# A change to a kernel

A Trainium2 kernel in raw Bass. Each change is traced through the code before it is run; then its result is given, and at the end why.

## The inputs

From the reference program:

~~~python
kernel_name = 'mk_decoder_preln_d1_seqx_r4_9b3c09'
~~~

The reference program's inputs, by name, type and shape:

~~~text
x: float32 [8, 512, 256]
ctx_768: float32 [8, 1601, 192]
mask_BxS2_bk0: bool [8, 1601]
L0_attn_Wq: float32 [256, 256]
L0_attn_bq: float32 [256]
L0_attn_Wk: float32 [256, 256]
L0_attn_bk: float32 [256]
L0_attn_Wv: float32 [256, 256]
L0_attn_bv: float32 [256]
L0_attn_Wm: float32 [256, 256]
L0_attn_bm: float32 [256]
L0_xattn_ln_x_g: float32 [192]
L0_xattn_ln_x_b: float32 [192]
L0_xattn_ln_l_g: float32 [256]
L0_xattn_ln_l_b: float32 [256]
L0_xattn_qn_g: float32 [64]
L0_xattn_kn_g: float32 [64]
L0_xattn_Wq: float32 [256, 256]
L0_xattn_Wkv: float32 [512, 192]
L0_xattn_Wlkv: float32 [512, 256]
L0_xattn_Wo: float32 [256, 256]
L0_xattn_bo: float32 [256]
L0_ffn_w_router: float32 [256, 8]
L0_ffn_w1: float32 [8, 256, 1024]
L0_ffn_b1: float32 [8, 1024]
L0_ffn_w2: float32 [8, 1024, 256]
L0_ffn_b2: float32 [8, 256]
~~~

## The kernel

This version passes the check below. Parts that the changes do not touch are left out, as marked.

~~~python
from contextlib import ExitStack
import concourse.bass as bass
from concourse import mybir
ALU = mybir.AluOpType
ACT = mybir.ActivationFunctionType
F32 = mybir.dt.float32
BF16 = mybir.dt.bfloat16
U32 = mybir.dt.uint32
U8 = mybir.dt.uint8
AX = mybir.AxisListType
ds = bass.ds
P = 128
B, S, D = 8, 512, 256
C = D // P
T = S // P
H, HS = 16, 16
SC, DC = 1601, 192
CT = -(-SC // P)
SCP = CT * P
KT = CT + T
XH, XD = 4, 64
E, HID, CAP = 8, 1024, 768
ST = CAP // P
# ... lines 24 to 26 left out
HEADROOM = 70.0
FAR = 1.0e6
Q_PARTS = [0, 0, 0, 1, 1, 2]
K_PARTS = [0, 1, 2, 0, 1, 0]
# ... lines 31 to 37 stand in the diff
NXU = XH * KT
NSU = H // 2 * 5
AHEAD = 3
HEAD_ROWS = 32
HEADS_UP = P // HEAD_ROWS
NG, NS = 2, 4
NPS, NPX = 10, 5
def steps(kind):
# ... lines 46 to 55 stand in the diff
        if u + AHEAD < NXU:
# ... lines 57 to 63 stand in the diff
        put(SCORES_AT + i * SCORES_PACE, "s_scores", i)
    for p in range(H // 2):
        put(SCORES_AT + (5 * p + 4) * SCORES_PACE + SUMS_LAG, "s_sums", p)
    for k in range(H // HEADS_UP):
        put(SCORES_AT + (10 * k + 9) * SCORES_PACE + SUMS_LAG + HEAD_LAG, "s_head", k)
    for h in range(XH):
# ... lines 70 to 83 stand in the diff
def placed(banks):
    after, total = {}, {}
    for kind in (FIRST, BOTH, LAST):
        n, after[kind] = 0, {}
        for step in steps(kind):
            n += banks.get(step[0], 0)
            after[kind][step] = n
        total[kind] = n
    return after, total
class Section:
    def __init__(self, kind, turn):
        self.kind, self.turn = kind, turn
        self.s = (turn, 1 if kind == BOTH else 0)
        self.x = (turn, 0)
        self.steps = steps(kind)
def sections(engine):
    yield Section(FIRST, 0)
    with engine.Fori(0, B - 1) as turn:
        yield Section(BOTH, turn)
# ... lines 103 to 106 left out
class Count:
    def __init__(self, sem, per, before=0):
        self.sem, self.per, self.before = sem, per, before
    def at(self, turn, k):
        return turn * self.per + (self.before + k)
    def of(self, element, k):
        turn, plus = element
        return turn * self.per + (self.before + plus * self.per + k)
class Tally:
    def __init__(self, sem, total):
        self.sem, self.total = sem, total
    def at(self, sec, k):
        if sec.kind == FIRST:
            return k
        return sec.turn * self.total[BOTH] + (self.total[FIRST] + k)
# ... lines 122 to 135 left out
def attention_and_routing(nc, a, kept, scratch):
    with ExitStack() as ctx:
        sb = lambda n, s, d=F32: ctx.enter_context(nc.sbuf_tensor(n, s, d))
        sem = lambda n: ctx.enter_context(nc.semaphore(n))
# ... lines 140 to 143 left out
        before = sb("before", [P, P])
        ones = sb("ones", [P, P])
        halves = sb("halves", [P, 2])
        minus_half = sb("minus_half", [P, KT * XH])
        eps = sb("eps", [P, T])
        rank = sb("rank", [P, T, E])
        w_self = {n: sb("w_" + n, [P, C, D]) for n in ("Wq", "Wk", "Wv", "Wm")}
        b_self = {n: sb("b_" + n, [P, C]) for n in ("bq", "bk")}
        spread = {n: sb("s_" + n, [P, D]) for n in ("bv", "bm", "bo")}
        xwqT = sb("xwqT", [P, C, D])
        xwoT = sb("xwoT", [P, C, D])
        xwlT = sb("xwlT", [P, C, 2 * D])
        xwcT = sb("xwcT", [P, C, 2 * D])
        router = sb("router", [P, C, E])
# ... lines 158 to 163 left out
        mask8 = sb("mask8", [B * CT, P], U8)
        maskf = sb("maskf", [B * CT, P])
        hide = sb("hide", [P, B * CT])
        ctx_bias = sb("ctx_bias", [P, B * CT])
        xs = sb("xs", [P, T, D])
        xx = sb("xx", [P, T, D])
        xn_s, xn_x = sb("xn_s", [P, T, D]), sb("xn_x", [P, T, D])
        xnT_s, xnT_x = sb("xnT_s", [P, C, S]), sb("xnT_x", [P, C, S])
        at_s, at_x = sb("at_s", [P, T, D]), sb("at_x", [P, T, D])
        stats = sb("stats", [P, CT, 6])
        tiles_of = {"s": T, "l": T, "c": CT, "r": T}
# ... lines 175 to 177 left out
        inv2 = sb("inv2", [P, T])
        stack = [sb("q_stack", [P, H, S], BF16), sb("k_stack", [P, H, S], BF16)]
        v_self = sb("v_self", [P, T, H, HEAD_ROWS])
# ... lines 181 to 189 stand in the diff
        key_bias = sb("key_bias", [P, KT])
        nmax_pad = sb("nmax", [P, P])
        nmax = nmax_pad[:, 0:H * T].rearrange("p (h t) -> p h t", h=H)
# ... lines 193 to 198 stand in the diff
        part_flat = pr_flat[:, 2 * C * S:].bitcast(BF16)
        part = [part_flat[:, i * 3 * C * S:(i + 1) * 3 * C * S].rearrange("p (j c s) -> p j c s", j=3, c=C)
                for i in range(2)]
# ... lines 202 to 204 left out
        qz = sb("qz", [P, XH, S])
        q_ss = sb("q_ss", [P, T * XH])
        q_inv = sb("q_inv", [P, T * XH])
        carry = sb("carry", [P, E])
        r = {n: sb("r_" + n, [P, T, E]) for n in ("lg", "ex", "pr", "eq", "oh0", "oh1", "m", "pos", "t")}
# ... lines 210 to 218 left out
        TOOK, n_products = placed(PRODUCTS)
        SCORED, n_scores = placed(SCORES)
        sems = {n: sem(n) for n in (
            "weights_loaded", "raw_loaded", "constants_made", "weight_turned", "weight_copied", "setup_step",
            "slots_cleared", "tables_made", "halves_made")}
        g_ready, g_taken = Tally(sem("product_ready"), n_products), Tally(sem("product_taken"), n_products)
        s_ready, s_done = Tally(sem("scores_ready"), n_scores), Tally(sem("exps_done"), n_scores)
        v_step = Tally(sem("vector_step"), {k: sum(DVE_STEPS[x] for x in st) for k, st in STAGES.items()})
        C_ = lambda n, per, before=0: Count(sem(n), per, before)
        x_in, c_in = C_("x_loaded", 16), C_("context_loaded", 32)
        normed = {n: C_(f"normed_{n}", 1) for n in tiles_of}
# ... lines 230 to 236 stand in the diff
        stored = C_("parts_stored", 6 * 16)
        stacked = C_("parts_stacked", 2 * NPART * 16)
        max_out, max_in = C_("maxima_stored", 16), C_("maxima_placed", 16)
        used = {"s": C_("self_probs_used", H // 2), "x": C_("cross_probs_used", NXU)}
        o_taken = {"s": C_("self_sums_taken", H // 4), "x": C_("cross_sums_taken", XH)}
        kb_ready = C_("key_bias_ready", 1)
        sq_ready = C_("key_squares_made", C)
        q_normed = C_("queries_normed", 1)
        x2_out = C_("residual_stored", 16, 1)
        ex_ready = C_("logit_exps_ready", 1)
        hot_ready = C_("choices_ready", 1)
        p_step = C_("pool_step", POOL_STEPS)
        slots_ready, scattered = C_("slots_ready", 2), C_("rows_scattered", 2 * T * 16)
        rows_free = C_("rows_free", 1, 1)
# ... lines 251 to 260 left out
        for i, n in enumerate(("g", "b")):
# ... lines 262 to 265 left out
        for i, n in enumerate(("qn_g", "kn_g")):
# ... lines 267 to 270 left out
        for b in range(B):
            m = a["mask_BxS2_bk0"][b, :]
            LOADS.append((mask8[b * CT:b * CT + full, :], m[0:full * P].rearrange("(t p) -> t p", p=P)))
            LOADS.append((mask8[b * CT + full:b * CT + full + 1, 0:left],
                          m[full * P:SC].rearrange("(a p) -> a p", a=1)))
        TURNED = [("Wq", 2, D, xwqT), ("Wo", 2, D, xwoT), ("Wlkv", 4, D, xwlT), ("Wkv", 4, DC, xwcT)]
        chunks = lambda w: [(k, min(P, w - k * P)) for k in range(-(-w // P))]
        @block.sync
        def _(sp):
            sp.wait_ge(sems["constants_made"], 4)
            for dst, src in LOADS:
                sp.dma_start(dst, src, allow_slow_non_contiguous=True).then_inc(sems["weights_loaded"], 16)
            for i, (n, t, w, _) in enumerate(TURNED):
                if i:
                    sp.wait_ge(sems["weight_turned"], C * i)
                sp.dma_start(raw[:, 0:t, 0:w], a["L0_xattn_" + n].rearrange("(t p) n -> p t n", p=P)
                             ).then_inc(sems["raw_loaded"], 16)
            for sec in sections(sp):
                for name, i in sec.steps:
                    if name == "load":
                        if sec.kind == BOTH:
                            sp.wait_ge(xx_made.sem, xx_made.of(sec.x, 1))
# ... lines 293 to 300 stand in the diff
                                     .rearrange("a p d -> (a p) d")).then_inc(c_in.sem, 16)
                    elif name == "s_parts" and i == 1:
                        for j in range(3):
                            for qk_ in range(2):
                                if j < 2:
                                    sp.wait_ge(rounded.sem, rounded.of(sec.s, 2 * j + qk_ + 1))
                                else:
                                    sp.wait_ge(rested.sem, rested.of(sec.s, 2 + qk_ + 1))
                                sp.dma_start(scratch["parts"][qk_, j, :, :].rearrange("(c p) s -> p c s", p=P),
                                             part[qk_][:, j, :, :]).then_inc(stored.sem, 16)
                        sp.wait_ge(stored.sem, stored.of(sec.s, 6 * 16))
                        for qk_, order in enumerate((Q_PARTS, K_PARTS)):
                            for j, p in enumerate(order):
                                sp.dma_start(stack[qk_][j * HS:(j + 1) * HS, :, :],
                                             scratch["parts"][qk_, p, :, :].rearrange("(h d) s -> d h s", d=HS)
                                             ).then_inc(stacked.sem, 16)
                    elif name == "s_maxT":
                        sp.wait_ge(g_taken.sem, g_taken.at(sec, TOOK[sec.kind][name, i]))
                        sp.dma_start(scratch["maxima"], nmaxT[:]).then_inc(max_out.sem, 16)
                        sp.wait_ge(max_out.sem, max_out.of(sec.s, 16))
                        sp.dma_start(stack[0][MAXROW:MAXROW + 1, :, :], scratch["maxima"]
                                     .rearrange("(a h t) p -> a h (t p)", a=1, h=H)).then_inc(max_in.sem, 16)
                    elif name == "r_stats":
                        sp.wait_ge(g_taken.sem, g_taken.at(sec, TOOK[sec.kind]["x_out", 0]))
                        sp.dma_start(scratch["resid"][rows(sec.x), :, :].rearrange("a (t p) d -> p (a t) d", p=P),
                                     xx[:]).then_inc(x2_out.sem, 16)
            sp.wait_ge(x2_out.sem, x2_out.at(B, 0))
        @block.gpsimd
        def _(pool):
            made = sems["constants_made"]
# ... lines 331 to 343 left out
            nc.gpsimd.memset(minus_half[:], -0.5).then_inc(made, 1)
# ... lines 345 to 351 left out
            for e in range(E):
                nc.gpsimd.memset(rank[:, :, e], float(E - e)).then_inc(made, 1)
            pool.wait_ge(made, 21 + E)
# ... lines 355 to 359 left out
            nc.gpsimd.memset(tick[:, 0:1], 0.0).then_inc(x2_out.sem, 1)
            for sec in sections(pool):
                n, ticks = [0], [1]
# ... lines 363 to 374 stand in the diff
                    for t in range(T):
                        add = nc.gpsimd.tensor_tensor(dst[:, t, :], src[:, t, :], spread[bias][:], ALU.add)
                    add.then_inc(done.sem, 1)
# ... lines 378 to 385 stand in the diff
                        step(nc.gpsimd.tensor_tensor(inv2[:], inv2[:], mv["l"][:, :, 1], ALU.mult))
# ... lines 387 to 394 stand in the diff
                        biased(xx, xs, "bo", xx_made)
                    elif name == "s_norm":
                        power("s")
                    elif name == "s_T":
                        pool.wait_ge(normed["s"].sem, normed["s"].of(sec.s, 1))
                        biased(xs, xs, "bm", xs_biased)
                    elif name == "l_qT":
# ... lines 402 to 410 stand in the diff
                        pool.wait_ge(slots_ready.sem, slots_ready.of(sec.x, 2))
                        held()
                        for t in range(T):
                            for k in range(2):
                                nc.gpsimd.indirect_dma_start(
                                    scratch["expert_in"], bass.IndirectOffsetOnAxis(slot[k][:, t:t + 1], 0),
                                    at_x[:, t, :], None, bounds_check=E * CAP - 1, oob_is_err=False
                                    ).then_inc(scattered.sem, 16)
                        pool.wait_ge(scattered.sem, scattered.of(sec.x, 2 * T * 16))
                        held()
                        nc.gpsimd.memset(tick[:, 0:1], 0.0).then_inc(rows_free.sem, 1)
# ... lines 422 to 429 stand in the diff
            for s in range(E * CAP // (P * T)):
                act.dma_start(scratch["expert_in"][s * P * T:(s + 1) * P * T, :]
                              .rearrange("(t p) d -> p t d", p=P), xn_x[:]).then_inc(sems["slots_cleared"], 16)
            for sec in sections(act):
                if sec.kind != FIRST:
                    act.wait_ge(g_taken.sem, g_taken.at(sec, 0))
                took = TOOK[sec.kind]
                for name, i in sec.steps:
                    k = SCORED[sec.kind][name, i]
                    if name == "s_q":
                        act.wait_ge(g_taken.sem, g_taken.at(sec, took[name, i]))
                        nc.scalar.activation(part[i][:, 0], qk[i], ACT.Copy).then_inc(rounded.sem, 1)
                    elif name == "s_rest":
                        act.wait_ge(rested.sem, rested.of(sec.s, i + 1))
                        nc.scalar.activation(part[i][:, 1], rest[i], ACT.Copy).then_inc(rounded.sem, 1)
                    elif name == "l_ss":
# ... lines 446 to 452 stand in the diff
                    elif name == "s_scores":
                        act.wait_ge(s_ready.sem, s_ready.at(sec, k))
                        if i >= NPS:
                            act.wait_ge(used["s"].sem, used["s"].of(sec.s, (i - NPS) // 5 + 1))
                        nc.scalar.activation(pr_s[:, i % NPS, :], SX(k - 1), ACT.Exp).then_inc(s_done.sem, 1)
                    elif name == "x_scores":
                        act.wait_ge(s_ready.sem, s_ready.at(sec, k))
# ... lines 460 to 466 stand in the diff
                        nc.scalar.activation(pr_x[:, i % NPX, :], SX(k - 1), ACT.Exp, bias=bias,
                                             scale=k_inv[:, j * XH + h:j * XH + h + 1]).then_inc(s_done.sem, 1)
                    elif name == "r_logits":
                        act.wait_ge(g_taken.sem, g_taken.at(sec, took[name, i]))
                        nc.scalar.activation(r["ex"][:], r["lg"][:], ACT.Exp).then_inc(ex_ready.sem, 1)
        @block.tensor
        def _(pe):
            mm, turn = nc.tensor.matmul, nc.tensor.transpose
            pe.wait_ge(sems["constants_made"], MADE)
            k = 0
            for i, (_, t, w, dst) in enumerate(TURNED):
                pe.wait_ge(sems["raw_loaded"], 16 * (i + 1))
                for ch, cw in chunks(w):
                    if k >= 4:
                        pe.wait_ge(sems["weight_copied"], k - 3)
                    for j in range(t):
                        last = turn(SX(k)[0:cw, j * P:(j + 1) * P], raw[:, j, ch * P:ch * P + cw], ident[:])
                    last.then_inc(sems["weight_turned"], 1)
                    k += 1
            pe.wait_ge(sems["setup_step"], 1)
            pe.wait_ge(sems["weight_copied"], k - 3)
            turn(SX(k)[:, 0:B * CT], maskf[:], ident[0:B * CT, 0:B * CT]).then_inc(sems["weight_turned"], 1)
            pe.wait_ge(sems["tables_made"], 1)
            pe.wait_ge(sems["weights_loaded"], 16 * len(LOADS))
            for sec in sections(pe):
                g, s = [0], [0]
                took = TOOK[sec.kind]
# ... lines 494 to 503 left out
                def whole(*step):
                    pe.wait_ge(g_taken.sem, g_taken.at(sec, took[step]))
                def turned(src, tiles, width=D):
                    for ch, cw in chunks(width):
                        for t0 in range(0, tiles, 4):
# ... lines 509 to 512 left out
                            last.then_inc(g_ready.sem, 1)
                def to_features(w, col, src, width, n, contract=D):
                    for t0 in range(0, n, 512):
# ... lines 516 to 520 left out
                        last.then_inc(g_ready.sem, 1)
                def to_tokens(w, col, src, tiles, contract=D):
                    for t0 in range(0, tiles, 2):
# ... lines 524 to 528 left out
                        last.then_inc(g_ready.sem, 1)
# ... lines 530 to 541 left out
                for name, i in sec.steps:
                    if name == "s_T":
                        pe.wait_ge(normed["s"].sem, normed["s"].of(sec.s, 1))
# ... lines 545 to 552 left out
                    elif name == "s_max":
# ... lines 554 to 565 left out
                        last.then_inc(g_ready.sem, 1)
                    elif name == "s_maxT":
                        whole("s_max", NSU - 1)
                        turn(bank()[:, 0:P], nmax_pad[:], ident[:]).then_inc(g_ready.sem, 1)
# ... lines 570 to 583 left out
                    elif name == "s_sums":
                        if i % 2 == 0 and i:
                            pe.wait_ge(o_taken["s"].sem, o_taken["s"].of(sec.s, i // 2))
                        if i == 0:
                            whole("s_v", 0)
                        pe.wait_ge(s_done.sem, s_done.at(sec, SCORED[sec.kind]["s_scores", 5 * i + 4]))
                        for hh in range(2):
# ... lines 591 to 593 left out
                            for k, (u, col) in enumerate(lies):
# ... lines 595 to 598 left out
                    elif name == "s_head":
# ... lines 600 to 603 left out
                        last.then_inc(g_ready.sem, 1)
                    elif name == "s_outT":
                        whole("s_head", H // HEADS_UP - 1)
                        turned(at_s, T)
                    elif name == "s_out":
                        whole("s_outT", 0)
                        to_tokens(w_self["Wm"], 0, xnT_s, T)
                    elif name == "l_T":
# ... lines 612 to 629 stand in the diff
                        to_tokens(xwcT, D, cT, CT)
                    elif name == "l_qT":
                        pe.wait_ge(q_normed.sem, q_normed.of(sec.x, 1))
                        turned(at_x, T)
                    elif name == "l_ss":
                        dst = bank()
                        pe.wait_ge(sq_ready.sem, sq_ready.of(sec.x, i + 1))
                        for j in range(KT):
                            last = mm(dst[:, 2 * j:2 * j + 2], xk2[:, j * P:(j + 1) * P], halves[:],
                                      start=True, stop=True)
                        last.then_inc(g_ready.sem, 1)
                    elif name == "x_scores":
                        h, j = divmod(i, KT)
                        dst = sbank()
                        if i == 0:
                            whole("l_qT", 0)
                        mm(dst, xk[:, h // 2, j * P:(j + 1) * P], qz[:, h, :], start=True, stop=True
# ... lines 647 to 652 stand in the diff
                        mm(O["x"][0:XD + 1, :], xv[:, j, h, :], pr_x[:, i % NPX, :], start=j == 0, stop=j == KT - 1
                           ).then_inc(used["x"].sem, 1)
                    elif name == "x_head":
# ... lines 656 to 659 left out
                        last.then_inc(g_ready.sem, 1)
                    elif name == "x_T":
                        whole("x_head", XH - 1)
                        turned(at_x, T)
                    elif name == "x_out":
                        whole("x_T", 0)
                        to_tokens(xwoT, 0, xnT_x, T)
                    elif name == "r_T":
                        pe.wait_ge(normed["r"].sem, normed["r"].of(sec.x, 1))
                        turned(at_x, T)
                    elif name == "r_logits":
                        whole("r_T", 0)
                        dst = bank()
                        for t in range(T):
                            for ch in range(C):
                                last = mm(dst[:, t * E:(t + 1) * E], xnT_x[:, ch, t * P:(t + 1) * P],
                                          router[:, ch, :], start=ch == 0, stop=ch == C - 1)
                        last.then_inc(g_ready.sem, 1)
                    elif name == "r_places":
                        dst = bank()
                        pe.wait_ge(hot_ready.sem, hot_ready.of(sec.x, 1))
                        for t in range(T + 1):
                            for u in range(min(t + 1, T)):
                                last = mm(dst[:, t * E:(t + 1) * E], before[:] if u == t else ones[:],
                                          r["m"][:, u, :], start=u == 0, stop=u == min(t, T - 1))
                        last.then_inc(g_ready.sem, 1)
                    assert g[0] == took[name, i] and s[0] == SCORED[sec.kind][name, i], (name, i, g, s)
        @block.vector
        def _(dve):
            V = nc.vector
            made = sems["setup_step"]
            dve.wait_ge(sems["constants_made"], MADE)
            dve.wait_ge(sems["weights_loaded"], 16 * len(LOADS))
            V.tensor_copy(maskf[:], mask8[:]).then_inc(made, 1)
            for h in range(2):
                V.memset(halves[h * XD:(h + 1) * XD, h:h + 1], 1.0).then_inc(sems["halves_made"], 1)
# ... lines 696 to 705 left out
            for _, t, w, dst in TURNED:
                for ch, cw in chunks(w):
                    dve.wait_ge(sems["weight_turned"], k + 1)
                    V.tensor_copy(dst[0:cw, ch, 0:t * P], SX(k)[0:cw, 0:t * P]).then_inc(sems["weight_copied"], 1)
                    k += 1
            dve.wait_ge(sems["weight_turned"], k + 1)
            V.tensor_scalar(hide[:], SX(k)[:, 0:B * CT], -1.0, -NEG, ALU.add, ALU.mult).then_inc(made, 1)
            dve.wait_ge(made, 7)
            dve.wait_ge(sems["halves_made"], 2)
            V.tensor_scalar(ctx_bias[:], hide[:], shift[:, 0:1], None, ALU.add).then_inc(sems["tables_made"], 1)
            dve.wait_ge(sems["tables_made"], 1)
            for sec in sections(dve):
                g, n = [0], [0]
                def took():
                    g[0] += 1
                    dve.wait_ge(g_ready.sem, g_ready.at(sec, g[0]))
# ... lines 722 to 726 left out
                def variances(k, src, column):
# ... lines 728 to 730 left out
                    V.memset(vtick[:, column:column + 1], 0.0)
                    for t in range(tiles_of[k]):
                        last = V.bn_aggr(mv[k][:, t, :], stats[:, t, :])
# ... lines 734 to 740 stand in the diff
                    last.then_inc(normed[k].sem, 1)
                def copied(dst, tiles=T, width=D, gain=None):
                    for ch, cw in chunks(width):
                        for t0 in range(0, tiles, 4):
                            w = min(4, tiles - t0) * P
                            src, to = took()[0:cw, 0:w], dst[0:cw, ch, t0 * P:t0 * P + w]
# ... lines 747 to 752 left out
                def values(first, tiles):
                    for t0 in range(0, tiles, 2):
                        w = min(2, tiles - t0)
                        V.tensor_copy(xv[:, first + t0:first + t0 + w, :, 0:XD],
                                      took()[:, 0:w * D].rearrange("p (t h d) -> p t h d", t=w, h=XH)
# ... lines 758 to 764 left out
                def divided(stage, heads, width, dst):
                    sums = took().rearrange("p (t h d) -> p t h d", t=T, h=heads)
# ... lines 767 to 772 left out
                def add_residual(x):
                    for t0 in range(0, T, 2):
                        V.tensor_tensor(x[:, t0:t0 + 2, :], took().rearrange("p (t d) -> p t d", t=2),
# ... lines 776 to 779 left out
                for name, i in sec.steps:
# ... lines 781 to 791 left out
                    elif name == "s_rest":
                        dve.wait_ge(rounded.sem, rounded.of(sec.s, i + 1))
                        V.tensor_tensor(rest[i], qk[i], part[i][:, 0], ALU.subtract).then_inc(rested.sem, 1)
                    elif name == "s_parts":
                        dve.wait_ge(rounded.sem, rounded.of(sec.s, 2 + i + 1))
                        V.tensor_tensor(part[i][:, 2], rest[i], part[i][:, 1], ALU.subtract).then_inc(rested.sem, 1)
                    elif name == "s_v":
                        for t0 in range(0, T, 2):
                            src = took()
                            for t in range(t0, t0 + 2):
                                ins = V.tensor_tensor(
                                    v_self[:, t, :, 0:HS],
                                    src[:, (t - t0) * D:(t - t0 + 1) * D].rearrange("p (h d) -> p h d", h=H),
                                    spread["bv"][:].rearrange("p (h d) -> p h d", h=H), ALU.add)
                            ins.then_inc(g_taken.sem, 1)
                    elif name == "s_max":
                        pair_, u = divmod(i, 5)
                        src = took()
# ... lines 810 to 818 left out
                    elif name == "s_maxT":
                        V.tensor_copy(nmaxT[:], took()[0:H * T, 0:P]).then_inc(g_taken.sem, 1)
# ... lines 821 to 823 left out
                        divided("s", HEADS_UP, HS, at_s[:, :, i * HEADS_UP * HS:(i + 1) * HEADS_UP * HS])
                    elif name == "s_outT":
                        copied(xnT_s)
# ... lines 827 to 844 stand in the diff
                        for t0 in range(0, T, 2):
                            V.tensor_copy(at_x[:, t0:t0 + 2, :], took().rearrange("p (t d) -> p t d", t=2)
                                          ).then_inc(g_taken.sem, 1)
                        dve.wait_ge(g_taken.sem, g_taken.at(sec, g[0]))
                        step(V.tensor_tensor(xn_x[:], at_x[:], at_x[:], ALU.mult))
                        step(V.tensor_reduce(q_ss[:], xn_x[:].rearrange("p t (h d) -> p (t h) d", h=XH), AX.X,
# ... lines 851 to 853 left out
                    elif name == "l_k":
                        for oc in range(C):
                            V.tensor_copy(xk[:, oc, SCP:], took()).then_inc(g_taken.sem, 1)
                    elif name == "l_v":
                        values(CT, T)
                        dve.wait_ge(q_powered.sem, q_powered.of(sec.x, 1))
                        V.tensor_tensor(at_x[:].rearrange("p t (h d) -> p (t h) d", h=XH),
                                        at_x[:].rearrange("p t (h d) -> p (t h) d", h=XH),
                                        q_inv[:].unsqueeze(2).to_broadcast([P, T * XH, XD]), ALU.mult
                                        ).then_inc(q_normed.sem, 1)
                    elif name == "c_k":
                        for oc in range(C):
                            for t0 in range(0, SCP, 512):
                                w = min(512, SCP - t0)
                                V.tensor_copy(xk[:, oc, t0:t0 + w], took()[:, 0:w]).then_inc(g_taken.sem, 1)
                    elif name == "c_v":
                        values(0, CT)
                    elif name == "l_qT":
                        for ch in range(C):
                            src = took()
# ... lines 874 to 917 left out
                    elif name == "r_places":
# ... lines 919 to 921 left out
                        V.tensor_tensor(carry[:], src[:, T * E:(T + 1) * E], carry[:], ALU.add).then_inc(g_taken.sem, 1)
# ... lines 923 to 943 left out
def experts_and_combine(nc, a, kept, scratch, out):
    with ExitStack() as ctx:
        sb = lambda n, s, d=F32: ctx.enter_context(nc.sbuf_tensor(n, s, d))
        sem = lambda n: ctx.enter_context(nc.semaphore(n))
# ... lines 948 to 968 left out
        GX, GO, GA = 2 * C, ST // 2, HC * 2
        C_ = lambda n, per, before=0: Count(sem(n), per, before)
        loaded = [C_(f"weights_in_{i}", 4 * 16) for i in range(2)]
        g_ready, g_taken = C_("ffn_product_ready", 2 * (GX + GO)), C_("ffn_product_taken", 2 * (GX + GO), 1)
# ... lines 973 to 983 left out
        def _(sp):
            sp.dma_start(b1_rows[:], a["L0_ffn_b1"].rearrange("e (c p) -> (e c) p", p=P)).then_inc(b1_in, 16)
            with sp.Fori(0, E // 2) as i:
                for j in range(2):
                    e = 2 * i + j
                    sp.wait_ge(stored[j].sem, stored[j].at(i, 0))
# ... lines 990 to 998 left out
            with sp.Fori(0, B // 2) as i:
                for j in range(2):
                    sp.wait_ge(out_done[j].sem, out_done[j].at(i, 0))
# ... lines 1002 to 1004 left out
        def _(act):
            act.wait_ge(b1_turned, 1)
            nc.scalar.activation(b1T[:], A(0)[:, 0:E * HC], ACT.Copy).then_inc(b1_kept, 1)
# ... lines 1008 to 1023 left out
            for j in range(2):
                act.wait_ge(stored[j].sem, stored[j].at(E // 2, 0))
# ... lines 1026 to 1033 left out
        def _(pe):
            mm = nc.tensor.matmul
            pe.wait_ge(b1_in, 16)
            nc.tensor.transpose(A(0)[:, 0:E * HC], b1_rows[:], ident[0:E * HC, 0:E * HC]).then_inc(b1_turned, 1)
            pe.wait_ge(b1_kept, 1)
            with pe.Fori(0, E // 2) as i:
# ... lines 1040 to 1047 left out
                for j in range(2):
                    pe.wait_ge(loaded[j].sem, loaded[j].at(i, 4 * 16))
                    for ch in range(C):
                        for half in range(2):
# ... lines 1052 to 1055 left out
                            last.then_inc(g_ready.sem, 1)
# ... lines 1057 to 1065 left out
                    for t in range(ST):
# ... lines 1067 to 1073 left out
                        if t % 2:
                            last.then_inc(g_ready.sem, 1)
        @block.vector
        def _(dve):
            V = nc.vector
            with dve.Fori(0, E // 2) as i:
                g = [0]
                def took():
                    g[0] += 1
                    dve.wait_ge(g_ready.sem, g_ready.at(i, g[0]))
                    return G(g[0] - 1)
                for j in range(2):
# ... lines 1086 to 1091 left out
                    for t in range(0, ST, 2):
                        V.tensor_tensor(oe[j][:, t:t + 2, :], took().rearrange("p (t d) -> p t d", t=2),
                                        b2[j][:].unsqueeze(1).to_broadcast([P, 2, D]), ALU.add).then_inc(g_taken.sem, 1)
# ... lines 1095 to 1107 left out
        def _(pool):
            for i, x in enumerate((g_taken, h_done, *stored, added, *out_done)):
                nc.gpsimd.memset(tick[:, 2 + i:3 + i], 0.0).then_inc(x.sem, 1)
            for j in range(2):
                pool.wait_ge(stored[j].sem, stored[j].at(E // 2, 0))
            with pool.Fori(0, B // 2) as i:
                for j in range(2):
# ... lines 1115 to 1121 left out
                    for k in range(2):
                        for t in range(T):
                            nc.gpsimd.indirect_dma_start(
                                y[j][:, k, t, :], None, scratch["expert_out"],
                                bass.IndirectOffsetOnAxis(rows_at[j][:, k, t:t + 1], 0),
                                bounds_check=E * CAP - 1, oob_is_err=False).then_inc(gathered[j].sem, 16)
# ... lines 1128 to 1146 left out
~~~

## The check

Each version is built for the chip and then run in the instruction-level simulator with its race detector on. The run must end, and the outputs must be finite and agree with the reference within bounds. A version can fail by a data race, a semaphore race, a deadlock, NaN or inf, wrong values, a read of memory that it has not written, or a refusal by the build. The simulator fills memory that was never written with NaN and refuses most reads of bytes that still belong to an earlier tile.

## Change 1, to the kernel above

~~~diff
--- before.py
+++ after.py
@@ -31,7 +31,7 @@
 NPART = len(Q_PARTS)
 MAXROW = NPART * HS
 MADE = 35
-DVE_STEPS = {"s": 6, "x": 52}
+DVE_STEPS = {"s": 10, "x": 48}
 POOL_STEPS = 5
 FIRST, BOTH, LAST = "first", "both", "last"
 STAGES = {FIRST: "s", BOTH: "sx", LAST: "x"}
@@ -46,10 +46,9 @@
     plan = []
     def put(at_, name, i=0):
         plan.append((at_, name, i))
-    head_ = [("l_stats", 0), ("c_stats", 0), ("load", 0), ("l_norm", 0), ("l_T", 0), ("c_norm", 0), ("c_T", 0),
-             ("l_q", 0), ("s_stats", 0), ("s_norm", 0), ("l_k", 0), ("s_T", 0), ("s_q", 0), ("s_q", 1), ("l_v", 0),
-             ("s_rest", 0), ("s_rest", 1), ("c_k", 0), ("s_parts", 0), ("s_parts", 1), ("s_v", 0), ("l_qT", 0),
-             ("c_v", 0), ("l_ss", 0), ("s_max", 0), ("s_max", 1), ("s_max", 2), ("l_ss", 1)]
+    head_ = [("x_base", 0), ("load", 0), ("c_k", 0), ("l_T", 0), ("l_k", 0), ("s_stats", 0), ("l_q", 0), ("s_norm", 0),
+             ("l_ss", 0), ("s_T", 0), ("s_q", 0), ("s_q", 1), ("l_ss", 1), ("l_v", 0), ("s_rest", 0), ("s_rest", 1),
+             ("s_v", 0), ("s_parts", 0), ("s_parts", 1), ("l_qT", 0), ("c_v", 0)]
     for k, (name, i) in enumerate(head_):
         put(k - 100, name, i)
     for u in range(-AHEAD, NXU):
@@ -57,7 +56,9 @@
             put(u, "x_scores", u + AHEAD)
         if u >= 0:
             put(u + 0.1, "x_sums", u)
-    for i in range(3, NSU):
+    for k, name in enumerate(("sc_stats", "sc_norm", "sc_T")):
+        put(CONTEXT_AT + CONTEXT_PACE * k, name)
+    for i in range(NSU):
         put(MAX_AT + i * MAX_PACE, "s_max", i)
     put(MAX_AT + NSU * MAX_PACE, "s_maxT")
     for i in range(NSU):
@@ -70,14 +71,15 @@
         put((h + 1) * KT - 1 + HEAD_LAG, "x_head", h)
     for k, name in enumerate(("x_T", "x_out", "r_stats", "r_norm", "r_T", "r_logits", "r_best", "r_places")):
         put(NXU + 1 + TAIL_PACE * k, name)
-    put(200, "s_outT")
-    put(201, "s_out")
+    for k, name in enumerate(("s_outT", "s_out", "sl_stats", "sl_norm")):
+        put(200 + k, name)
     order = sorted(plan, key=lambda x: x[0])
     return [(name, i) for _, name, i in order if ("s" if name[0] == "s" or name == "load" else "x") in STAGES[kind]]
-MAX_AT, MAX_PACE = 0.5, 0.5
-SCORES_AT, SCORES_PACE, SUMS_LAG = 27.5, 1.25, 3.0
+CONTEXT_AT, CONTEXT_PACE = 1.2, 3.0
+MAX_AT, MAX_PACE = 6.5, 0.5
+SCORES_AT, SCORES_PACE, SUMS_LAG = 33.5, 1.2, 3.0
 HEAD_LAG, TAIL_PACE = 1.0, 1.5
-PRODUCTS = {"l_T": C, "c_T": C * -(-CT // 4), "l_q": T // 2, "l_k": C, "l_v": T // 2, "s_T": C, "s_q": C, "s_v": T // 2,
+PRODUCTS = {"l_T": C, "sc_T": C * -(-CT // 4), "l_q": T // 2, "l_k": C, "l_v": T // 2, "s_T": C, "s_q": C, "s_v": T // 2,
             "c_k": C * -(-SCP // 512), "l_qT": C, "c_v": -(-CT // 2), "l_ss": 1, "s_max": 1, "s_maxT": 1, "x_T": C, "s_head": 1, "x_head": 1,
             "x_out": T // 2, "r_T": C, "r_logits": 1, "r_places": 1, "s_outT": C, "s_out": T // 2}
 SCORES = {"x_scores": 1, "s_scores": 1}
@@ -181,9 +183,7 @@
         cb = sb("cb", [P, CT, D])
         cT = sb("cT", [P, C, SCP])
         xk = sb("xk", [P, C, KT * P])
-        cT_flat = cT[:].rearrange("p c s -> p (c s)")
-        raw = cT_flat[:, 0:4 * D].rearrange("p (t d) -> p t d", t=4)
-        xk2 = cT_flat[:, 0:KT * P]
+        raw = cT[:].rearrange("p c s -> p (c s)")[:, 0:4 * D].rearrange("p (t d) -> p t d", t=4)
         xv = sb("xv", [P, KT, XH, XD + 1])
         k_ss = sb("k_ss", [P, KT * XH])
         k_inv = sb("k_inv", [P, KT * XH])
@@ -193,6 +193,7 @@
         nmaxT = sb("nmaxT", [H * T, P], BF16)
         pr_s = sb("pr_s", [P, NPS, S])
         pr_x = sb("pr_x", [P, NPX, S])
+        xk2 = pr_x[:].rearrange("p n s -> p (n s)")[:, 0:KT * P]
         pr_flat = pr_s[:].rearrange("p n s -> p (n s)")
         pair = lambda x: x.rearrange("p (c s) -> p c s", c=C)
         qk = [pair(pr_flat[:, i * C * S:(i + 1) * C * S]) for i in range(2)]
@@ -230,7 +231,7 @@
         padded = {n: C_(f"variance_padded_{n}", 1) for n in tiles_of}
         powered = {n: C_(f"inverse_ready_{n}", 1) for n in tiles_of}
         q_padded, q_powered = C_("query_squares_ready", 1), C_("query_inverse_ready", 1)
-        k_powered = C_("key_inverse_ready", 1)
+        k_powered = C_("key_inverse_ready", C)
         xs_biased, xx_made = C_("self_bias_added", 1), C_("cross_bias_added", 1)
         rounded = C_("parts_rounded", 4)
         rested = C_("rests_made", 4)
@@ -293,8 +294,6 @@
                             sp.wait_ge(normed["l"].sem, normed["l"].of(sec.x, 1))
                         sp.dma_start(xs[:], a["x"][rows(sec.s), :, :].rearrange("a (t p) d -> p (a t) d", p=P)
                                      ).then_inc(x_in.sem, 16)
-                        if sec.kind == BOTH:
-                            sp.wait_ge(g_taken.sem, g_taken.at(sec, TOOK[BOTH]["c_T", 0]))
                         sp.dma_start(cb[:, 0:full, 0:DC], a["ctx_768"][rows(sec.s), 0:full * P, :]
                                      .rearrange("a (t p) d -> p (a t) d", p=P)).then_inc(c_in.sem, 16)
                         sp.dma_start(cb[0:left, full, 0:DC], a["ctx_768"][rows(sec.s), full * P:SC, :]
@@ -363,12 +362,12 @@
                 def step(ins):
                     n[0] += 1
                     ins.then_inc(p_step.sem, 1)
-                    pool.wait_ge(p_step.sem, p_step.of(sec.x, n[0]))
+                    pool.wait_ge(p_step.sem, p_step.of(sec.s, n[0]))
                 def held():
                     ticks[0] += 1
                     nc.gpsimd.tensor_tensor(tick[:, ticks[0]:ticks[0] + 1], ones[0:1, 0:1], ones[0:1, 0:1], ALU.add)
                 def power(k):
-                    pool.wait_ge(padded[k].sem, padded[k].of(sec.s if k == "s" else sec.x, 1))
+                    pool.wait_ge(padded[k].sem, padded[k].of(sec.x if k == "r" else sec.s, 1))
                     nc.gpsimd.tensor_tensor(inv[k][:], var[k][:], minus_half[:, 0:tiles_of[k]], ALU.pow
                                             ).then_inc(powered[k].sem, 1)
                 def biased(dst, src, bias, done):
@@ -378,8 +377,8 @@
                 if sec.kind != FIRST:
                     pool.wait_ge(g_taken.sem, g_taken.at(sec, 0))
                 for name, i in sec.steps:
-                    if name == "l_norm":
-                        pool.wait_ge(padded["l"].sem, padded["l"].of(sec.x, 1))
+                    if name == "sl_norm":
+                        pool.wait_ge(padded["l"].sem, padded["l"].of(sec.s, 1))
                         i1 = inv["l"][:]
                         step(nc.gpsimd.tensor_tensor(i1, var["l"][:], minus_half[:, 0:T], ALU.pow))
                         step(nc.gpsimd.tensor_tensor(inv2[:], i1, i1, ALU.mult))
@@ -387,8 +386,9 @@
                         step(nc.gpsimd.tensor_tensor(inv2[:], inv2[:], eps[:], ALU.add))
                         step(nc.gpsimd.tensor_tensor(inv2[:], inv2[:], minus_half[:, 0:T], ALU.pow))
                         nc.gpsimd.tensor_tensor(i1, i1, inv2[:], ALU.mult).then_inc(powered["l"].sem, 1)
-                    elif name == "c_norm":
+                    elif name == "sc_norm":
                         power("c")
+                    elif name == "x_base":
                         nc.gpsimd.tensor_copy(key_bias[:, 0:CT], ctx_bias[:, ds(sec.x[0] * CT, CT)]
                                               ).then_inc(kb_ready.sem, 1)
                         pool.wait_ge(x2_out.sem, x2_out.of(sec.x, 0))
@@ -402,9 +402,11 @@
                         pool.wait_ge(q_padded.sem, q_padded.of(sec.x, 1))
                         nc.gpsimd.tensor_tensor(q_inv[:], q_ss[:], minus_half[:, 0:T * XH], ALU.pow
                                                 ).then_inc(q_powered.sem, 1)
-                    elif name == "l_ss" and i == C - 1:
+                    elif name == "l_ss":
                         pool.wait_ge(g_taken.sem, g_taken.at(sec, TOOK[sec.kind][name, i]))
-                        nc.gpsimd.tensor_tensor(k_inv[:], k_ss[:], minus_half[:], ALU.pow).then_inc(k_powered.sem, 1)
+                        two = lambda x: x[:].rearrange("p (j h) -> p j h", h=XH)[:, :, 2 * i:2 * i + 2]
+                        nc.gpsimd.tensor_tensor(two(k_inv), two(k_ss), two(minus_half), ALU.pow
+                                                ).then_inc(k_powered.sem, 1)
                     elif name == "r_norm":
                         power("r")
                     elif name == "r_places":
@@ -422,8 +424,7 @@
                 if sec.kind == FIRST:
                     pool.wait_ge(sems["slots_cleared"], 16 * (E * CAP // (P * T)))
                     nc.gpsimd.memset(tick[:, 1:2], 0.0).then_inc(rows_free.sem, 1)
-                else:
-                    assert n[0] == p_step.per, n
+                assert n[0] == (p_step.per if "s" in STAGES[sec.kind] else 0), n
         @block.scalar
         def _(act):
             act.wait_ge(sems["constants_made"], 4)
@@ -446,7 +447,6 @@
                         if i == 0:
                             act.wait_ge(g_taken.sem, g_taken.at(sec, took["c_k", 0]))
                             act.wait_ge(g_taken.sem, g_taken.at(sec, took["l_k", 0]))
-                            act.wait_ge(g_ready.sem, g_ready.at(sec, took["c_v", 0]))
                         else:
                             act.wait_ge(g_ready.sem, g_ready.at(sec, took[name, i - 1]))
                         nc.scalar.activation(xk2, xk[:, i, :], ACT.Square).then_inc(sq_ready.sem, 1)
@@ -460,7 +460,9 @@
                         h, j = divmod(i, KT)
                         if i == 0:
                             act.wait_ge(kb_ready.sem, kb_ready.of(sec.x, 1))
-                            act.wait_ge(k_powered.sem, k_powered.of(sec.x, 1))
+                            act.wait_ge(g_ready.sem, g_ready.at(sec, took["l_ss", C - 1]))
+                        if i % (2 * KT) == 0:
+                            act.wait_ge(k_powered.sem, k_powered.of(sec.x, i // (2 * KT) + 1))
                         if i >= NPX:
                             act.wait_ge(used["x"].sem, used["x"].of(sec.x, i - NPX + 1))
                         bias = key_bias[:, j:j + 1] if j < CT else shift[:, 0:1]
@@ -612,18 +614,17 @@
                         pe.wait_ge(normed["l"].sem, normed["l"].of(sec.x, 1))
                         turned(xn_x, T)
                     elif name == "l_q":
-                        whole("l_T", 0)
                         to_tokens(xwqT, 0, xnT_x, T)
                     elif name == "l_k":
+                        whole("l_T", 0)
                         for oc in range(C):
                             to_features(xwlT, oc * P, xnT_x, P, S)
                     elif name == "l_v":
                         to_tokens(xwlT, D, xnT_x, T)
-                    elif name == "c_T":
-                        pe.wait_ge(normed["c"].sem, normed["c"].of(sec.x, 1))
+                    elif name == "sc_T":
+                        pe.wait_ge(normed["c"].sem, normed["c"].of(sec.s, 1))
                         turned(cb, CT)
                     elif name == "c_k":
-                        whole("c_T", 0)
                         for oc in range(C):
                             to_features(xwcT, oc * P, cT, P, SCP)
                     elif name == "c_v":
@@ -647,6 +648,8 @@
                            ).then_inc(s_ready.sem, 1)
                     elif name == "x_sums":
                         h, j = divmod(i, KT)
+                        if i == 0:
+                            whole("c_v", 0)
                         if j == 0 and h:
                             pe.wait_ge(o_taken["x"].sem, o_taken["x"].of(sec.x, h))
                         pe.wait_ge(s_done.sem, s_done.at(sec, SCORED[sec.kind]["x_scores", i]))
@@ -734,7 +737,7 @@
                     step(last)
                     V.tensor_scalar(var[k][:], mv[k][:, :, 1], EPS, None, ALU.add).then_inc(padded[k].sem, 1)
                 def normalise(k, dst, src):
-                    dve.wait_ge(powered[k].sem, powered[k].of(sec.s if k == "s" else sec.x, 1))
+                    dve.wait_ge(powered[k].sem, powered[k].of(sec.x if k == "r" else sec.s, 1))
                     for t in range(tiles_of[k]):
                         last = V.tensor_scalar(dst[:, t, :], src[:, t, :], mv[k][:, t, 0:1], inv[k][:, t:t + 1],
                                                ALU.subtract, ALU.mult)
@@ -827,18 +830,21 @@
                     elif name == "s_out":
                         dve.wait_ge(xs_biased.sem, xs_biased.of(sec.s, 1))
                         add_residual(xs)
-                    elif name == "l_stats":
+                    elif name == "sl_stats":
+                        dve.wait_ge(g_taken.sem, g_taken.at(sec, g[0]))
                         variances("l", xs, 1)
-                    elif name == "l_norm":
+                    elif name == "sl_norm":
+                        if sec.kind == FIRST:
+                            dve.wait_ge(sems["slots_cleared"], 16 * (E * CAP // (P * T)))
                         normalise("l", xn_x, xs)
-                    elif name == "c_stats":
-                        dve.wait_ge(c_in.sem, c_in.of(sec.x, 32))
+                    elif name == "sc_stats":
+                        dve.wait_ge(c_in.sem, c_in.of(sec.s, 32))
                         variances("c", cb[:, :, 0:DC], 2)
-                    elif name == "c_norm":
+                    elif name == "sc_norm":
                         normalise("c", cb[:, :, 0:DC], cb[:, :, 0:DC])
                     elif name == "l_T":
                         copied(xnT_x, gain=ln_l)
-                    elif name == "c_T":
+                    elif name == "sc_T":
                         copied(cT, CT, gain=ln_x)
                     elif name == "l_q":
                         dve.wait_ge(rows_free.sem, rows_free.of(sec.x, 0))
~~~

### Trace

1. The diff, hunk by hunk.
- `DVE_STEPS` goes from 6/52 to 10/48.
- `head_` is reordered; `x_base` is new. `sc_stats`, `sc_norm`, `sc_T` sit at 1.2, 4.2, 7.2, `s_max` starts at 6.5, `s_scores` at 33.5 with pace 1.2, and `sl_stats`, `sl_norm` at 202, 203.
- `PRODUCTS` renames `c_T` to `sc_T`.
- `xk2` moves from `cT` to `pr_x`; `raw` stays in `cT`.
- `k_powered` counts C per element.
- SP drops the wait before the `cb` loads.
- Pool: `p_step` and `padded` for l and c go by `sec.s`; key inverse by halves; assert changed.
- ACT: the `c_v` wait goes; waits on `l_ss` and per-half `k_powered` arrive.
- PE: `whole("l_T", 0)` moves to `l_k`, `whole("c_T", 0)` goes, `x_sums` gains `whole("c_v", 0)`.
- DVE: l and c norms move to stage s, with waits on `g_taken` and `slots_cleared`.

2. Stages. `name[0] == "s"` puts all the `sc_` and `sl_` names in FIRST and BOTH. So the norm and the transposed context of element n+1 are made during the x stage of element n. In FIRST they run for element 0; in LAST none runs. `x_base` falls in BOTH and LAST.

3. Do the step counts add up? Two variances move, and the constants move by 4, so each must count 2 steps. One `step(last)` is visible; the `bn_stats` lines are left out. With 2 for `variances("s")` plus four `divided` calls the old 6 is reached, which fits. Pool has five `step` calls, now in `sl_norm`; `POOL_STEPS` is 5, and the new assert wants 5 in FIRST and BOTH, 0 in LAST. `p_step.of(sec.s, n)` gives 1..5 in FIRST, 6..10 in BOTH turn 0. Consistent.

4. Products. CT=13, T=4, KT=17. Stage s was 2+4+2+40+1+4+2+2 = 57; with `sc_T` = 2·4 = 8 it is 65. Stage x falls from 47 to 39. BOTH stays 104. FIRST was odd and is still odd, so any dependence of the two G banks on parity is unchanged. `bank()` itself is left out.

5. Does `xk2` fit in `pr_x`? It needs 17·128 = 2176 floats; `pr_x` has 5·512 = 2560. It covers units 0 to 3 and part of 4. Definition order is right: `pr_x` stands just above. Old readers are the previous section's `x_sums`. ACT waits `g_taken.at(sec, 0)` at section entry, and the taken products of the last `x_head` and of `x_T` lie behind every `x_sums` in PE order. The second Square waits `g_ready` for `l_ss` 0, so PE has finished the first read. The first `x_scores` Exp waits `g_ready.at(sec, took["l_ss", C - 1])`, so the second read is also over before unit 0 is overwritten. PE reads after `sq_ready`. All three directions close.

6. Key inverse. `l_ss` i gives heads 2i, 2i+1; Pool handles columns `2 * i:2 * i + 2` after `g_taken` of that step. ACT at i=0 waits k_powered 1, at i=34 (h=2) waits 2, and in between heads 0 and 1 need only the first half. SBUF operands of equal [128, 17, 2] shape suit Pool. Pool overwrites `k_inv` only after its section-entry wait, hence after last section's Exp reads. The DVE lines that fill `k_ss` are left out.

7. Is the `cb` load safe without its wait? In BOTH, SP waits `normed["l"].of(sec.x, 1)`, which now comes from the previous section's `sl_norm`. In DVE order that follows `sc_T`, where `took()` waited for the PE transposes of `cb`. So the old reads and in-place writes are done. `xs`: `xx_made` covers the Pool read in `x_base`, and the same `normed` the DVE read. The new data is awaited by `c_in.of(sec.s, 32)`, both DMAs in full.

8. `cT`: who writes before `c_k`? `sc_T` copies in the previous section. The first `c_k` product has no `whole`. Bank reuse must wait for products at most two back, or the whole previous section; the last four are `s_outT` and `s_out`, far behind `sc_T`, and DVE takes in order. The wait lines are left out, but reuse of two banks cannot do with less. In the other direction, `sc_T` at 7.2 overwrites `cT` after `c_k` and `c_v` were issued earlier on PE, and matmuls complete in program order before `g_ready`. Setup reads of `raw` finish before `weight_turned`, which DVE waits.

9. `xn_x`. ACT's DMAs read it for `slots_cleared`; FIRST now waits for 16·12 before `sl_norm`. In BOTH, `l_T` on PE reads it, and DVE reuses it as scratch in `l_q` only after taking the `l_q` product, which stands behind `l_T`. `sl_norm` at 203 comes after the last x step at 79.5. PE awaits `normed["l"]` element n, incremented last section.

10. Does `sl_stats` read a stale `xs`? `add_residual` wrote it just before; the Trainium skill's VectorE page says DRAIN does not make same-engine read-after-write safe. `dve.wait_ge(g_taken.sem, g_taken.at(sec, g[0]))` supplies the semaphore. `x_base` on Pool reads `xs` after `g_taken.at(sec, 0)`, complete as well.

11. Reordered readers. `l_k` precedes `l_q` on PE and carries `whole("l_T", 0)`. `l_ss` 0 needs `c_k` and `l_k` taken, both earlier. `x_scores` 0 waits `l_qT`, whose counter covers `xk`. `xv` from `c_v` was formerly covered by later counts; the new `whole("c_v", 0)` at `x_sums` 0 replaces that. `l_v` precedes `c_v`.

12. Can a cycle arise? Start of BOTH: Pool `x_base` needs `x2_out`, stored by SP in its previous section; SP `load` needs `xx_made`; DVE takes `c_k`, `l_T`, `l_k` with no need of the load, then `s_stats`. DVE `l_q` precedes Pool's query inverse, which precedes Pool `s_norm`; same order on both. For `s_scores` 10 at 45.5, ACT needs `s_sums` 0 at 41.3; `s_scores` 15 at 51.5 needs sums at 47.3; the margin stays 4.2. `x_scores` i at i−3 needs `x_sums` i−5 at i−4.9. `s_sums` 2 at 53.3 needs DVE's `s_sums` 1 at 47.3. `s_maxT` at 26.5 precedes 33.5. `sc_norm` on Pool and DVE follows `sc_stats`. No cycle.

13. Shared small tiles. `stats` is rewritten only after the stepped aggregate; `mv`, `var`, `inv` of l and c are rewritten after `powered` or `padded` has been passed by the other engine. `key_bias` is rewritten after section entry, behind the Exp readers.

14. Weighing. No printed line leaves an access open. The riskiest new access is the Square into `pr_x`, closed by ACT's `g_taken.at(sec, 0)` before it and `g_ready` of `l_ss` after it; next is the `cb` load, closed by `normed["l"]`. The remaining risk is in omitted lines: `bank()`, the DVE `l_ss` branch and the step count in `variances`. The forecast is that the version passes.

Verdict before the run: it passes the check (chance of passing: 86 in 100).

### Result

The version passed the check.

## Why change 1 passed

A near version failed with a data race:

~~~text
RaceCondition: Single-core race (core 0)
READ(xv) without proper synchronization with prior op WRITE(xv) which is DVE instruction #2196, but this READ is only synchronized with DVE instructions through #2195.
Prior Instruction I-5324 : DVE TensorCopy wait:S[product_ready]>=819 out=[dt.float32@xv_set+2600:[[4420, 128], [65, 8], [1, 64]]] in=[dt.float32@psum_set+512:[[4096, 128], [1, 512]]]  update:S[product_taken]++1
[cut]
~~~

From that version to this one:

~~~diff
--- before.py
+++ after.py
@@ -649,4 +649,6 @@
                     elif name == "x_sums":
                         h, j = divmod(i, KT)
+                        if i == 0:
+                            whole("c_v", 0)
                         if j == 0 and h:
                             pe.wait_ge(o_taken["x"].sem, o_taken["x"].of(sec.x, h))
~~~

The place most easily broken is PE's first reads of `xv`. DVE's `values(0, CT)` fills it from seven `c_v` products, and `x_sums` reads `xv[:, j, h, :]`.

In the kernel before the change both `l_ss` steps came after `c_v`. The first Exp waited for `k_powered`, and Pool raised that after `g_taken` of the last `l_ss`. DVE takes products in order, so every `c_v` copy was done before PE passed `s_done`. The new `head_` puts `l_ss` before `c_v`, so that chain ends too early. `whole("c_v", 0)` at `i == 0` replaces it.

The near version lacks only that wait and its `if`. Its message names a DVE TensorCopy waiting for `product_ready` 819, which is 7·104 + 65 + 26. In LAST, 20 products precede `c_v`, so 26 is its sixth, and offset 2600 = 10·260 is tiles 10 and 11. The READ instruction is cut. It is likely `x_sums` 10 in LAST, where no s step supplies a later bank wait in between.

The deciding rule comes from the code and the message: a PE read of `xv` needs a wait reaching the DVE copy that wrote it. The Trainium skill also requires an explicit semaphore between engines. The simulator pass settles nothing about the chip.

The trace in hindsight. The forecast was right. Step 11 decided it: `whole("c_v", 0)` replaces the order that later counts used to give to `xv`. It did not trace the old `k_powered` chain, and step 14 ranked the Square into `pr_x` above this read. One sentence of step 12 is false: Pool's query inverse stands in its `l_qT` branch, so in the new `head_` it comes after Pool's `s_norm`, not before it. The absence of a cycle still holds, because Pool's steps between `x_base` and `l_qT` (`s_norm`, both `l_ss`, `s_T`) wait only for DVE steps that come before DVE's `l_v`, where DVE waits for `q_powered`. Step 4's totals 65, 39 and 104 agree with the 819 in the message. Steps 3, 4, 6 and 8 rested partly on left-out lines: the `bn_stats` loop, `bank()` and the DVE `l_ss` branch. The pass settles, for the checker, that step counts and bank waits hold.

To carry over. When a reordering moves a step behind the one whose semaphore covered it indirectly, look for each reader that relied on that chain and for the direct wait that replaces it, also in the section kind that has fewer steps.
